# A change to a kernel

A Trainium2 kernel in raw Bass. Each change is traced through the code before it is run; then its result is given, and at the end why.

## The inputs

From the reference program:

~~~python
kernel_name = 'mk_xattn_ffn_d1_seqx_r2_c568e7'
~~~

The reference program's inputs, by name, type and shape:

~~~text
x: float32 [8, 512, 512]
ctx_1024: float32 [8, 512, 512]
L0_xattn_Wq: float32 [512, 512]
L0_xattn_bq: float32 [512]
L0_xattn_Wk: float32 [512, 512]
L0_xattn_bk: float32 [512]
L0_xattn_Wv: float32 [512, 512]
L0_xattn_bv: float32 [512]
L0_xattn_Wo: float32 [512, 512]
L0_xattn_bo: float32 [512]
L0_ffn_w_gate: float32 [1536, 512]
L0_ffn_w_up: float32 [1536, 512]
L0_ffn_w_down: float32 [512, 1536]
~~~

## The kernel

This version passes the check below. Parts that the changes do not touch are left out, as marked.

~~~python
from contextlib import ExitStack
import concourse.bass as bass
import numpy as np
from concourse import mybir
from concourse.alu_op_type import AluOpType as ALU
F32, F16, BF16 = mybir.dt.float32, mybir.dt.float16, mybir.dt.bfloat16
I16, U16 = mybir.dt.int16, mybir.dt.uint16
ACT = mybir.ActivationFunctionType
AXX = mybir.AxisListType.X
P = 128
B, S, E = 8, 512, 512
H, D = 16, 32
I = 1536
C = E // P
ST = S // P
HG = P // D
IC = I // P
BLOCK = 32
EPS = 1e-5
TINY = 1e-12
QMAX_W, QMAX_A = 7.0, 32767.0
X_UP = 16.0
W_UP = 256.0
QK_UP = 8.0
PROJ_DOWN = 1.0 / (X_UP * W_UP)
M_DOWN = 64.0
EXP_SCALE = 1.0 / (float(np.sqrt(D)) * QK_UP * QK_UP)
MASKED = -float(2.0 ** 100)
ROLE_Q = ("hi", "lo", "hi")
ROLE_K = ("hi", "hi", "lo")
KROWS = 3 * D
MROWS = KROWS + 2
PAIRS_LOOPED = 2
class Count:
    def __init__(self, sem):
        self.sem, self.n, self.turn, self.growth = sem, 0, None, 0
    def value(self, back=0):
        assert self.turn is None or self.n > back
        return self.n - back if self.turn is None else self.turn * self.growth + (self.n - back)
    def up(self, k=1):
        self.n += k
        return self.value()
    def enter(self, turn, growth):
        self.turn, self.growth, self.entered = turn, growth, self.n
    def leave(self, turns):
        assert self.n - self.entered == self.growth, (self.sem, self.n - self.entered, self.growth)
        self.turn, self.n = None, self.n + (turns - 1) * self.growth
def wait(eng, count_or_sem, value=None, past=None):
    sem = count_or_sem.sem if isinstance(count_or_sem, Count) else count_or_sem
    if value is None:
        value = count_or_sem.value()
    if not isinstance(value, int) or value > 0:
        eng.wait_ge(sem, value)
        if past and not isinstance(value, int):
            eng.sem_inc(past, 1)
class Batch:
    def __init__(self, c, turn=None):
        self.c, self.turn, self.par = c, turn, c % 2
    def index(self):
        return self.c if self.turn is None else self.turn * 2 + self.c
    def step(self, k):
        return Batch(self.c + k, self.turn)
def weight_stage(nc, wf, attn_w, wf_parts, wa_parts):
    N = IC // 2
    NB = 2 * 512 // BLOCK
    with ExitStack() as ctx:
        def sb(n, s, d):
            return ctx.enter_context(nc.sbuf_tensor("w_" + n, s, d))
# ... lines 69 to 77 left out
        bank = [ctx.enter_context(nc.psum_tensor(f"w_bank{k}", [P, 2, 512], F32)) for k in range(2)]
        def sem(n):
            return ctx.enter_context(nc.semaphore("w_" + n))
# ... lines 81 to 84 left out
        s_hi = sem("hi")
# ... lines 86 to 90 left out
        with nc.Block() as block:
            @block.sync
            def _(sp):
                def load(k, n):
                    sp.dma_start(raw[k][:], wf[n].rearrange("k p c -> p k c")).then_inc(s_in[k], 16)
                def store(k, n):
                    sp.wait_ge(s_lo, n + 1)
                    sp.dma_start(wf_parts[n].rearrange("k p a c -> p k a c"), parts[k][:]).then_inc(s_out[k], 16)
# ... lines 99 to 120 left out
            def _(pool):
                pool.memset(ident[:], 0.0).then_inc(s_id, 1)
                pool.wait_ge(s_id, 1)
                pool.affine_select(out=ident[:], in_=ident[:], compare_op=ALU.not_equal, fill=1.0, base=0,
                                   pattern=[[-1, P]], channel_multiplier=1).then_inc(s_id, 1)
            @block.scalar
            def _(act):
                for m in range(4):
                    act.wait_ge(s_ain[m % 2], 16 * (m // 2 + 1))
                    if m >= 2:
                        act.wait_ge(s_aout[m % 2], 16)
                    act.activation(ap[m % 2][:, 0], aw[m % 2][:], ACT.Copy, scale=W_UP).then_inc(s_ahi, 1)
                def pair(k, n, first):
                    act.wait_ge(s_t, n + 1)
                    if not first:
                        act.wait_ge(s_out[k], n * 8 - k * 8)
                    act.activation(parts[k][:, :, 0], bank[k][:], ACT.Copy, scale=W_UP).then_inc(s_hi, 1)
                pair(0, 0, True)
                pair(1, 1, True)
# ... lines 140 to 143 left out
            def _(dve):
# ... lines 145 to 164 left out
                def low(k, n):
                    dve.wait_ge(s_hi, n + 1)
                    dve.scalar_tensor_tensor(parts[k][:, :, 1], bank[k][:], W_UP, parts[k][:, :, 0],
                                             ALU.mult, ALU.subtract).then_inc(s_lo, 1)
# ... lines 169 to 180 left out
                def pair(k, n, first):
                    pe.wait_ge(s_q, n * 5 + 5)
                    if not first:
                        pe.wait_ge(s_lo, n - 1)
                    for t in range(2):
                        for c in range(C):
                            cols = slice(c * P, (c + 1) * P)
                            last = pe.transpose(bank[k][:, t, cols], deq[k][:, t, cols], ident[:])
                    last.then_inc(s_t, 1)
# ... lines 190 to 194 left out
def attention_stage(nc, x, ctxT, wa_parts, biases, rope, x1, xn2T, peak):
    with ExitStack() as ctx:
        def sb(n, s, d):
            return ctx.enter_context(nc.sbuf_tensor("a_" + n, s, d))
        def sem(n):
            return ctx.enter_context(nc.semaphore("a_" + n))
        W = {m: sb("W" + m, [P, 2, C, E], F16) for m in "qkvo"}
# ... lines 202 to 205 left out
        ct = sb("ct", [P, C, S], F32)
        sum1 = [ct[:, k] for k in range(2)]
        resid = [ct[:, 2 + k] for k in range(2)]
        xp = sb("xp", [P, 2, C, S], F16)
        cp = sb("cp", [P, 2, C, S], F16)
        tmp = sb("tmp", [P, 4, S], F32)
# ... lines 212 to 230 left out
        def ps(n, d=F32):
            return ctx.enter_context(nc.psum_tensor("a_" + n, [P, 512], d))
        proj = [ps(f"proj{k}") for k in range(2)]
# ... lines 234 to 245 left out
        s_evac = sem("proj_evac")
# ... lines 247 to 249 left out
        s_hi, s_lo = sem("hi"), sem("lo")
# ... lines 251 to 255 left out
        s_pv, s_pvread, s_norm = sem("pv"), sem("pv_read"), sem("norm")
# ... lines 257 to 265 left out
            s_norm: 16, s_aohi: 8, s_aolo: 8, s_res[0]: 64, s_res[1]: 64, s_resb: 8, s_x1: 8, s_ln2: 16, s_rstd2: 16,
            s_xn2: 8, s_peak: 10, s_x1out[0]: 64, s_x1out[1]: 64, s_xn2out: 32,
        }
        def run(eng, counts, turn):
            turn(Batch(-2), False, False)
            turn(Batch(-1), False, True)
            turn(Batch(0), False, True)
            turn(Batch(1), True, True)
            with eng.Fori(0, PAIRS_LOOPED) as i:
                for c in counts:
                    c.enter(i, growth[c.sem])
                turn(Batch(2, i), True, True)
                turn(Batch(3, i), True, True)
            for c in counts:
                c.leave(PAIRS_LOOPED)
            turn(Batch(6), True, True)
            turn(Batch(7), True, False)
            turn(Batch(8), True, False)
        def order(b, has_prev, has_next):
            here, n, p, nn = 0 <= b.c < B, b.step(1), b.step(-1), b.step(2)
            has_next_but_one = b.turn is not None or b.c + 2 < B
            def both(g, i):
                return ("exp", b, g, i), ("scores", b, g + 1, i)
            for step in (
                ("x", n),
                *both(0, 0), *both(0, 1), ("out", p, 0), *both(0, 2), *both(0, 3), *both(0, 4),
                ("out", p, 1), ("rows", b, 1), ("pv", b, 0), ("out", p, 2), ("ao_norm", b, 0),
                *both(1, 0), *both(1, 1), ("out", p, 3), ("out_end", p), *both(1, 2), ("ao_parts", b, 0),
                ("k", n, 0), *both(1, 3), *both(1, 4),
                ("k", n, 1), ("rows", b, 2), ("pv", b, 1), ("k", n, 2), ("ao_norm", b, 1),
                *both(2, 0), *both(2, 1), ("k", n, 3), *both(2, 2), ("k_end", n), *both(2, 3),
                ("ao_parts", b, 1), ("xn2", p), ("load", nn), *both(2, 4),
                ("q", n, 0), ("rows", b, 3), ("pv", b, 2), ("q", n, 1), ("ao_norm", b, 2),
                ("exp", b, 3, 0), ("exp", b, 3, 1), ("q", n, 2), ("exp", b, 3, 2), ("exp", b, 3, 3), ("q", n, 3),
                ("exp", b, 3, 4), ("q_end", n), ("ao_parts", b, 2),
                ("pv", b, 3), ("v", n, 0), ("v", n, 1), ("ao_norm", b, 3), ("norm_x", nn), ("v", n, 2),
                ("scores", n, 0, 0), ("scores", n, 0, 1), ("ao_parts", b, 3), ("v", n, 3), ("c_high", nn),
                *(("scores", n, 0, i) for i in range(2, 5)), ("rows", n, 0), ("c_low", nn),
            ):
                if (step[1] is b and here or step[1] is n and has_next or step[1] is p and has_prev
                        or step[1] is nn and has_next_but_one):
                    yield step
        def heads_blocks(pair, transposed):
            a, z = 2 * pair, 2 * pair + 1
            if transposed:
                return [[(a, 0, 0)], [(a, 1, 0), (a, 3, 384)], [(z, 0, 0)], [(z, 1, 0), (z, 3, 384)],
                        [(a, 2, 0), (z, 2, 256)]]
            return [[(a, 3, 0)], [(a, 2, 0), (a, 0, 384)], [(z, 3, 0)], [(z, 2, 0), (z, 0, 384)],
                    [(a, 1, 0), (z, 1, 256)]]
        def two_units(i, transposed):
            return [(u, heads_blocks(u // 5, transposed)[u % 5]) for u in (2 * i, 2 * i + 1)]
        def stack(sp, dst, src, roles, s):
            for j in range(HG):
                for r, role in enumerate(roles):
                    sp.dma_start(dst[r * D:(r + 1) * D, :, j, :],
                                 src[j * D:(j + 1) * D, 0 if role == "hi" else 1, :, :]).then_inc(s, 16)
        s_past = {e: sem(f"past_{e}") for e in ("sp", "pool", "dve", "act")}
        with nc.Block() as block:
            @block.sync
            def _(sp):
                def sp_wait(*what):
                    wait(sp, *what, past=s_past["sp"])
# ... lines 328 to 338 left out
                def load_resid(t, st):
                    sp_wait(x1c)
                    sp.dma_start(resid[st % 2], x[t.index(), st * P:(st + 1) * P, :]).then_inc(s_res[st % 2], 16)
                def turn(b, has_prev, has_next):
                    for kind, t, *arg in order(b, has_prev, has_next):
                        if kind == "load":
# ... lines 345 to 349 left out
                            sp_wait(clo)
                            sp.dma_start(ct[:], ctxT[t.index()].rearrange("(c p) t -> p c t", p=P)).then_inc(s_c, 16)
                        elif kind == "c_low":
                            clo.up()
# ... lines 354 to 386 left out
                        elif kind == "xn2":
                            full.up(ST)
                            sp_wait(s_evac, evac.up(ST))
                            sp.dma_start(xn2T[t.index()], ct[:]).then_inc(s_xn2out, 16)
                            xn2out.up(16)
                run(sp, counts, turn)
# ... lines 393 to 396 left out
            def _(pool):
                def pool_wait(*what):
                    wait(pool, *what, past=s_past["pool"])
# ... lines 400 to 419 left out
                def resid_bias(st):
                    pool_wait(s_res[st % 2], res[st % 2].up(16))
                    pool.tensor_tensor(resid[st % 2], resid[st % 2], b_o[:], ALU.add).then_inc(s_resb, 1)
                def turn(b, has_prev, has_next):
                    for kind, t, *arg in order(b, has_prev, has_next):
# ... lines 425 to 432 left out
                        elif kind in "kq":
                            eo = arg[0]
                            pool_wait(s_rot, rotc.up())
                            pool.tensor_tensor(rot[:, eo % 2], rot[:, eo % 2], sin[:], ALU.mult).then_inc(s_mul, 1)
                        elif kind == "out":
                            if arg[0] == 0:
# ... lines 439 to 451 left out
            @block.scalar
            def _(act):
                full, lo, xn2c, clo = (Count(s) for s in (s_full, s_lo, s_xn2, s_clo))
                tfull, pv, c_in, summ, norm, aolo = (Count(s) for s in (s_tfull, s_pv, s_c, s_sum, s_norm, s_aolo))
                kst, qst = Count(s_kst), Count(s_qst)
                x1out, xn2out = [Count(s) for s in s_x1out], Count(s_xn2out)
                counts = [full, lo, xn2c, clo, tfull, pv, c_in, summ, norm, aolo, kst, qst, *x1out, xn2out]
                act.wait_ge(s_w, 160)
                act.wait_ge(s_dc, 4)
                def high(item):
                    wait(act, s_sum, summ.up())
                    act.activation(qkp[:, 0, item], tmp[:, item], ACT.Copy).then_inc(s_hi, 1)
                def turn(b, has_prev, has_next):
                    for kind, t, *arg in order(b, has_prev, has_next):
                        if kind == "c_high":
                            wait(act, s_c, c_in.up(16))
                            wait(act, full)
                            act.activation(cp[:, 0], ct[:], ACT.Copy, scale=X_UP).then_inc(s_chi, 1)
                        elif kind == "c_low":
                            clo.up()
                        elif kind == "x":
                            for ec in range(C):
                                wait(act, s_full, full.up())
                                wait(act, s_lo, lo.value(3))
                                act.activation(xp[:, 0, ec], proj[ec % 2][:], ACT.Copy, scale=X_UP).then_inc(s_hi, 1)
                                act.activation(tmp[:, ec], proj[ec % 2][:], ACT.Copy, scale=X_UP).then_inc(s_evac, 1)
                                lo.up()
                        elif kind in "kq":
                            bias = b_k if kind == "k" else b_q
                            for eo in arg:
                                wait(act, s_full, full.up())
                                wait(act, s_lo, lo.value(3))
                                act.activation(tmp[:, eo], proj[eo % 2][:], ACT.Identity, bias=bias[:, eo:eo + 1],
                                               scale=PROJ_DOWN * QK_UP).then_inc(s_evac, 1)
                                lo.up()
                                if eo == 2:
                                    wait(act, qst if kind == "k" else kst)
                                if eo >= 2:
                                    high(eo - 2)
                        elif kind in ("k_end", "q_end"):
                            high(2)
                            high(3)
                            (kst if kind == "k_end" else qst).up(192)
                        elif kind == "v":
                            for tb in arg:
                                wait(act, s_full, full.up())
                                act.activation(v[:, tb], proj[tb % 2][:], ACT.Copy, scale=PROJ_DOWN * X_UP).then_inc(s_evac, 1)
                        elif kind == "exp":
                            for u, _ in two_units(arg[1], True):
                                wait(act, s_tfull, tfull.up())
                                if u == 0:
                                    wait(act, pv)
                                act.activation(pt[:, u], sct[u % 2][:], ACT.Exp, scale=EXP_SCALE).then_inc(s_exp, 1)
                        elif kind == "pv":
                            wait(act, s_pv, pv.up())
                            wait(act, aolo)
                            act.activation(att[:], ps_o[:], ACT.Copy).then_inc(s_pvread, 1)
                            act.activation(rden[:], ps_d[:], ACT.Copy).then_inc(s_pvread, 1)
                        elif kind == "ao_parts":
                            g = arg[0]
                            wait(act, s_norm, norm.up(2))
                            act.activation(aop[t.par][:, 0, g], att[:], ACT.Identity,
                                           bias=b_v[:, g:g + 1]).then_inc(s_aohi, 1)
                            aolo.up()
                        elif kind == "out":
                            for st in arg:
                                wait(act, s_full, full.up())
                                wait(act, clo)
                                if st == 0:
                                    wait(act, xn2out)
                                wait(act, x1out[st % 2])
                                if st >= 2:
                                    wait(act, s_xn2, xn2c.value(1))
                                act.activation(sum1[st % 2], proj[st % 2][:], ACT.Copy,
                                               scale=PROJ_DOWN).then_inc(s_evac, 1)
                                x1out[st % 2].up(16)
                                xn2c.up()
                        elif kind == "xn2":
                            for st in range(ST):
                                wait(act, s_full, full.up())
                                for c in x1out:
                                    wait(act, c)
                                act.activation(ct[:, st], proj[st % 2][:], ACT.Copy).then_inc(s_evac, 1)
                            xn2out.up(16)
                run(act, counts, turn)
            @block.vector
            def _(dve):
                x_in, rstdc, ln, xn = Count(s_x), Count(s_rstd), Count(s_ln), Count(s_xn)
                hi, evac, mul, summ, rotc = Count(s_hi), Count(s_evac), Count(s_mul), Count(s_sum), Count(s_rot)
                chi, lo, sfull, sread, mc, minn = (Count(s) for s in (s_chi, s_lo, s_sfull, s_sread, s_m, s_min))
                pvr, norm, aohi, resb = Count(s_pvread), Count(s_norm), Count(s_aohi), Count(s_resb)
                cosc, aolo = Count(s_cos), Count(s_aolo)
                x1c, ln2, rstd2c, xn2c, pk = Count(s_x1), Count(s_ln2), Count(s_rstd2), Count(s_xn2), Count(s_peak)
                counts = [x_in, rstdc, ln, xn, hi, evac, mul, summ, rotc, chi, lo, sfull, sread, mc, minn,
                          pvr, norm, aohi, resb, x1c, ln2, rstd2c, xn2c, pk, aolo, cosc]
                dve.memset(peak[:], 0.0).then_inc(s_dc, 1)
                for k in range(2):
                    dve.memset(ks[k][KROWS:P, :, :, :], M_DOWN)
                dve.wait_ge(s_w, 160)
                for t, up in ((b_q, QK_UP), (b_k, QK_UP), (b_v, X_UP)):
                    dve.tensor_scalar(t[:], t[:], up, None, ALU.mult).then_inc(s_dc, 1)
                def rotate(item):
                    wait(dve, s_evac, evac.up())
                    wait(dve, summ, past=s_past["dve"])
                    dve.stream_shuffle(rot[:, item % 2], tmp[:, item % 4],
                                       [(d + D // 2) % D for d in range(D)]).then_inc(s_rot, 1)
                    rotc.up()
                    wait(dve, s_rot, rotc.value())
                    dve.tensor_tensor(tmp[:, item % 4], tmp[:, item % 4], cos[:], ALU.mult).then_inc(s_cos, 1)
                def rope_sum(item):
                    wait(dve, s_cos, cosc.up())
                    wait(dve, s_mul, mul.up())
                    dve.tensor_tensor(tmp[:, item % 4], tmp[:, item % 4], rot[:, item % 2], ALU.add).then_inc(s_sum, 1)
                    summ.up()
                def low(item, dst):
                    wait(dve, s_hi, hi.up())
                    dve.tensor_tensor(dst[:, 1, item % 4], tmp[:, item % 4], dst[:, 0, item % 4],
                                      ALU.subtract).then_inc(s_lo, 1)
                    lo.up()
                def norm_x1(st):
                    wait(dve, s_rstd2, rstd2c.up(2))
                    dve.tensor_scalar(xt[:, st], sum1[st % 2], mv2[:, st, 0:1], rstd2[:, st:st + 1],
                                      ALU.subtract, ALU.mult).then_inc(s_xn2, 1)
                    xn2c.up()
                def top_x1(st):
                    wait(dve, s_xn2, xn2c.value())
                    wait(dve, s_peak, pk.value())
                    dve.tensor_reduce(peak_b[:, st:st + 1], xt[:, st], AXX, ALU.max,
                                      apply_absolute_value=True).then_inc(s_peak, 1)
                    pk.up()
                def turn(b, has_prev, has_next):
                    for kind, t, *arg in order(b, has_prev, has_next):
# ... lines 584 to 662 left out
                        elif kind == "out":
                            for st in arg:
                                wait(dve, s_evac, evac.up())
                                wait(dve, s_resb, resb.up())
                                dve.tensor_tensor(sum1[st % 2], sum1[st % 2], resid[st % 2], ALU.add).then_inc(s_x1, 1)
                                wait(dve, s_x1, x1c.up())
                                wait(dve, xn2c)
                                dve.bn_stats(stats2[:, st], sum1[st % 2]).then_inc(s_ln2, 1)
                                wait(dve, s_ln2, ln2.up(), past=s_past["dve"])
                                dve.bn_aggr(mv2[:, st], stats2[:, st]).then_inc(s_ln2, 1)
# ... lines 673 to 684 left out
            def _(pe):
# ... lines 686 to 691 left out
                def next_bank():
                    evac.up()
                    wait(pe, s_evac, evac.value(2))
                    return proj[(evac.n - 1) % 2]
                def product(bank, left, right):
                    n = 0
                    for c in range(C):
                        for a, z in ((0, 0), (0, 1), (1, 0)):
                            last = pe.matmul(bank[:], left(a, c), right(z, c), start=n == 0, stop=n == 3 * C - 1)
                            n += 1
                    last.then_inc(s_full, 1)
                def turn(b, has_prev, has_next):
                    for kind, t, *arg in order(b, has_prev, has_next):
# ... lines 705 to 755 left out
                        elif kind == "exp":
# ... lines 757 to 759 left out
                            for _, blocks in two_units(i, True):
                                exp.up()
                                wait(pe, s_exp, exp.value(2))
                                bank = sct[(exp.n - 1) % 2]
                                for j, tb, col in blocks:
# ... lines 765 to 770 left out
                        elif kind == "pv":
                            g = arg[0]
                            wait(pe, exp)
                            wait(pe, pvr)
                            where = {}
# ... lines 776 to 806 left out
T = B
PIECES = 3
CH = IC // PIECES
CW = PIECES * S
RING = 6
RMAX = bass.bass_isa.ReduceOp.max
(X_MAX, X_S, X_INV, X_UNIT, G_MAX, G_S, G_INV, U_MAX, U_S, U_INV, F_MAX, F_UNIT, F_S, F_INV,
 O_MAX, O_UNIT, O_S, O_MUL, TOP, TMP, N_SCALARS) = range(21)
def tiles_in_pairs(eng, counts, growth, turn):
    turn(0, False)
    with eng.Fori(0, T // 2 - 2) as i:
        for c in counts:
            c.enter(i, growth[c.sem])
        turn(i * 2 + 2, False)
    for c in counts:
        c.leave(T // 2 - 2)
    turn(T - 2, True)
def three_pass_product(pe, bank, chunks, left, right):
    n = 0
    for c in range(chunks):
        for a, z in ((0, 0), (0, 1), (1, 0)):
            last = pe.matmul(bank, left(a, c), right(z, c), start=n == 0, stop=n == 3 * chunks - 1)
            n += 1
    return last
class Scalars:
    def __init__(self, dve, table, sem):
        self.dve, self.table, self.sem, self.n = dve, table, sem, 0
    def col(self, k):
        return self.table[:, k:k + 1]
    def after(self, ins):
        ins.then_inc(self.sem, 1)
        self.n += 1
        self.dve.wait_ge(self.sem, self.n)
    def quantisation(self, top, unit, scale, inverse):
        dve, col = self.dve, self.col
        if unit is None:
            self.after(dve.tensor_scalar(col(scale), col(top), 1.0 / QMAX_A, TINY, ALU.mult, ALU.max))
            self.after(dve.reciprocal(col(inverse), col(scale)))
            return
        self.after(dve.tensor_scalar(col(TMP), col(top), col(unit), 1.0 / QMAX_A, ALU.mult, ALU.mult))
        self.after(dve.tensor_scalar(col(scale), col(TMP), TINY, None, ALU.max))
        self.after(dve.reciprocal(col(TMP), col(scale)))
        self.after(dve.tensor_tensor(col(inverse), col(TMP), col(unit), ALU.mult))
def gate_stage(nc, wf, wf_parts, xn2T, x_int, g_raw, table, peak_x, peak_g, w_next):
    NB = 2 * 512 // BLOCK
    W_AT, W_DONE = (0, 3, 6), (2, 5, 8)
    with ExitStack() as ctx:
        def sb(n, s, d):
            return ctx.enter_context(nc.sbuf_tensor("g_" + n, s, d))
        def sem(n):
            return ctx.enter_context(nc.semaphore("g_" + n))
# ... lines 858 to 860 left out
        xp = [sb(f"xp{k}", [P, 2, C, S], F16) for k in range(2)]
        stage = [sb(f"stage{k}", [P, PIECES, S], F32) for k in range(2)]
        top = sb("top", [P, 2 * CH], F32)
        bank = [ctx.enter_context(nc.psum_tensor(f"g_bank{k}", [P, S], F32)) for k in range(RING)]
# ... lines 865 to 869 left out
        wbank = ctx.enter_context(nc.psum_tensor("g_wbank", [P, 2, 512], F32))
# ... lines 871 to 876 left out
        s_int, s_hi, s_lo = sem("int"), sem("hi"), sem("lo")
        s_full, s_evac, s_top, s_peak = sem("full"), sem("evac"), sem("top"), sem("peak")
# ... lines 879 to 883 left out
        with nc.Block() as block:
            @block.sync
            def _(sp):
                def sp_wait(*what):
                    wait(sp, *what, past=s_past["sp"])
                ints, lo, evac, wq = Count(s_int), Count(s_lo), Count(s_evac), Count(s_wq)
                def load_weights(j, tile):
                    for k in range(2):
                        sp.dma_start(wraw[j][:, k], wf[tile + k]).then_inc(s_wraw[j], 16)
                def load(k, t):
                    sp_wait(s_int, ints.value(1))
                    ints.up()
                    sp.dma_start(xn[k][:], xn2T[t]).then_inc(s_x[k], 16)
# ... lines 897 to 904 left out
                def store_parts(k, t):
                    sp_wait(s_lo, lo.up())
                    sp.dma_start(x_int[t], xp[k][:]).then_inc(s_xst[k], 16)
                def turn(t, last):
                    for k in range(2):
# ... lines 910 to 930 left out
            def _(pool):
                pool.memset(ident[:], 0.0).then_inc(s_id, 1)
                pool.wait_ge(s_id, 1)
                pool.affine_select(out=ident[:], in_=ident[:], compare_op=ALU.not_equal, fill=1.0, base=0,
                                   pattern=[[-1, P]], channel_multiplier=1).then_inc(s_id, 1)
                pool.wait_ge(s_ready, 1)
                pool.partition_all_reduce(table[:, X_MAX:X_MAX + 1], table[:, TOP:TOP + 1], P, RMAX).then_inc(s_max, 1)
            @block.scalar
            def _(act):
                ints, full, xst, st, tops = (Count(s_int), Count(s_full), [Count(s) for s in s_xst],
                                             [Count(s) for s in s_st], Count(s_top))
                def high(k):
                    wait(act, s_int, ints.up())
                    wait(act, full)
                    wait(act, xst[k])
                    xst[k].up(16)
                    act.activation(xp[k][:, 0], xi[k][:], ACT.Copy).then_inc(s_hi, 1)
                wt = Count(s_wt)
                def weights_high(t, j):
                    wait(act, s_wt, wt.up(), past=s_past["act"])
                    for k in range(2):
                        act.activation(w_next[:, t * 3 + (2 * j + k), 0].rearrange("p c n -> p (c n)"), wbank[:, k],
                                       ACT.Copy, scale=W_UP).then_inc(s_whi, 1)
                def turn(t, last):
                    for k in range(2):
                        for c in range(CH):
# ... lines 957 to 964 left out
                            for j in range(PIECES):
                                wait(act, s_full, full.up())
                                act.activation(stage[c % 2][:, j], bank[(c * PIECES + j) % RING][:],
                                               ACT.Copy).then_inc(s_evac, 1)
                    weights_high(t, 2)
                high(0)
                tiles_in_pairs(act, [ints, full, *xst, *st, tops, wt], growth, turn)
            @block.vector
            def _(dve):
# ... lines 974 to 981 left out
                def integers(k):
                    wait(dve, s_x[k], x[k].up(16))
                    wait(dve, s_lo, lo.value(1))
                    dve.tensor_scalar(xi[k][:].rearrange("p c (s n) -> p c s n", s=ST),
                                      xn[k][:].rearrange("p s (c n) -> p c s n", c=C),
                                      sc.col(X_INV), None, ALU.mult).then_inc(s_int, 1)
                    wait(dve, s_hi, hi.up())
                    dve.tensor_tensor(xp[k][:, 1], xi[k][:], xp[k][:, 0], ALU.subtract).then_inc(s_lo, 1)
                    lo.up()
                wq, wraw_in, whi, wlo = Count(s_wq), [Count(s) for s in s_wraw], Count(s_whi), Count(s_wlo)
# ... lines 992 to 1008 left out
                def weights_low(t, j):
                    wait(dve, s_whi, whi.up(2))
                    for k in range(2):
                        hi_part, lo_part = (w_next[:, t * 3 + (2 * j + k), a].rearrange("p c n -> p (c n)") for a in range(2))
                        dve.scalar_tensor_tensor(lo_part, wbank[:, k], W_UP, hi_part,
                                                 ALU.mult, ALU.subtract).then_inc(s_wlo, 1)
                    wlo.up(2)
# ... lines 1016 to 1038 left out
            def _(pe):
                lo, evac, wq, wlo = Count(s_lo), Count(s_evac), Count(s_wq), Count(s_wlo)
                pe.wait_ge(s_id, 2)
                def transpose_weights(j):
                    wait(pe, s_wq, wq.up(5))
                    wait(pe, wlo)
                    wlo.up(2)
                    for k in range(2):
                        for c in range(C):
                            cols = slice(c * P, (c + 1) * P)
                            last = pe.transpose(wbank[:, k, cols], wdeq[j][:, k, cols], ident[:])
                    last.then_inc(s_wt, 1)
                def turn(t, last):
                    for k in range(2):
                        wait(pe, s_lo, lo.up())
                        for ic in range(IC):
# ... lines 1055 to 1060 left out
                            three_pass_product(pe, bank[ic % RING][:], C, lambda a, c: w[:, ic, a, c],
                                               lambda z, c: xp[k][:, z, c]).then_inc(s_full, 1)
                    transpose_weights(2)
                tiles_in_pairs(pe, [lo, evac, wq, wlo], growth, turn)
def up_stage(nc, x_int, g_raw, u_raw, table, peak_g, peak_u, peak_f, gq, w):
    with ExitStack() as ctx:
        def sb(n, s, d):
            return ctx.enter_context(nc.sbuf_tensor("u_" + n, s, d))
        def sem(n):
            return ctx.enter_context(nc.semaphore("u_" + n))
        xp = [sb(f"xp{k}", [P, 2, C, S], F16) for k in range(2)]
# ... lines 1072 to 1076 left out
        bank = [ctx.enter_context(nc.psum_tensor(f"u_bank{k}", [P, S], F32)) for k in range(RING)]
# ... lines 1078 to 1081 left out
        s_full, s_evac, s_top, s_peak = sem("full"), sem("evac"), sem("top"), sem("peak")
# ... lines 1083 to 1087 left out
        with nc.Block() as block:
            @block.sync
            def _(sp):
                def sp_wait(*what):
                    wait(sp, *what, past=s_past["sp"])
                evac, gqc = Count(s_evac), Count(s_gq)
                def load_gate(t, c):
                    sp_wait(s_gq, gqc.value(1))
                    gqc.up()
                    sp.dma_start(raw[c % 2][:], g_raw[t, c]).then_inc(s_g[c % 2], 16)
                def turn(t, last):
                    for k in range(2):
                        for c in range(CH):
                            sp_wait(s_evac, evac.up(PIECES))
                            sp.dma_start(u_raw[t + k, c], stage[c % 2][:].rearrange("p a n -> p (a n)")
                                         ).then_inc(s_st[c % 2], 16)
                            if c == 0 and not (last and k):
                                sp.dma_start(xp[1 - k][:], x_int[t + k + 1]).then_inc(s_x[1 - k], 16)
                            if not (last and k and c + 2 >= CH):
                                load_gate(t + k + (c + 2) // CH, (c + 2) % CH)
                sp.dma_start(xp[0][:], x_int[0]).then_inc(s_x[0], 16)
                load_gate(0, 0)
                load_gate(0, 1)
# ... lines 1111 to 1114 left out
            def _(pool):
                pool.wait_ge(s_ready, 1)
                pool.partition_all_reduce(table[:, G_MAX:G_MAX + 1], table[:, TOP:TOP + 1], P, RMAX).then_inc(s_max, 1)
            @block.scalar
            def _(act):
# ... lines 1120 to 1122 left out
                def turn(t, last):
                    for k in range(2):
                        for c in range(CH):
# ... lines 1126 to 1131 left out
                            act.activation(ints, raw[c % 2][:], ACT.Copy,
                                           scale=table[:, G_INV:G_INV + 1]).then_inc(s_gq, 1)
                            for j in range(PIECES):
                                wait(act, s_full, full.up())
                                act.activation(stage[c % 2][:, j], bank[(c * PIECES + j) % RING][:],
                                               ACT.Copy).then_inc(s_evac, 1)
                            wait(act, s_gq, gqc.up())
                            wait(act, s_ftop, ftop.value(1), past=s_past["act"])
                            ftop.up()
                            act.activation(sig[c % 2][:], ints, ACT.Sigmoid,
                                           scale=table[:, G_S:G_S + 1]).then_inc(s_sig, 1)
                tiles_in_pairs(act, [full, tops, ftop, gqc, *st, *g], growth, turn)
            @block.vector
# ... lines 1145 to 1179 left out
            def _(pe):
                x, evac = [Count(s) for s in s_x], Count(s_evac)
                def turn(t, last):
                    for k in range(2):
                        wait(pe, s_x[k], x[k].up(16))
                        for ic in range(IC):
                            evac.up()
                            wait(pe, s_evac, evac.value(RING))
                            three_pass_product(pe, bank[ic % RING][:], C, lambda a, c: w[:, ic, a, c],
                                               lambda z, c: xp[k][:, z, c]).then_inc(s_full, 1)
                tiles_in_pairs(pe, [*x, evac], growth, turn)
def peak_stage(nc, u_raw, table, peak_u, peak_f, peak_o, gq):
    with ExitStack() as ctx:
        def sb(n, s, d):
            return ctx.enter_context(nc.sbuf_tensor("p_" + n, s, d))
        def sem(n):
            return ctx.enter_context(nc.semaphore("p_" + n))
# ... lines 1197 to 1209 left out
        with nc.Block() as block:
            @block.sync
            def _(sp):
                def sp_wait(*what):
                    wait(sp, *what, past=s_past["sp"])
                uqc = Count(s_uq)
                def turn(t, last):
                    for k in range(2):
                        for c in range(CH):
                            sp_wait(s_uq, uqc.value(1))
                            uqc.up()
                            sp.dma_start(raw[c % 2][:], u_raw[t + k, c]).then_inc(s_u[c % 2], 16)
                tiles_in_pairs(sp, [uqc], growth, turn)
            @block.gpsimd
            def _(pool):
                pool.wait_ge(s_ready, 1)
                pool.partition_all_reduce(table[:, U_MAX:U_MAX + 1], table[:, TOP:TOP + 1], P, RMAX).then_inc(s_max, 1)
                pool.wait_ge(s_ready, 2)
                pool.partition_all_reduce(table[:, F_MAX:F_MAX + 1], table[:, TOP:TOP + 1], P, RMAX).then_inc(s_max, 1)
            @block.scalar
            def _(act):
                f, fq, o, u, sigqc, sig_c = Count(s_f), Count(s_fq), Count(s_o), [Count(s) for s in s_u], Count(s_sigq), Count(s_sig)
                act.wait_ge(s_set, 1)
                def sigmoid(t, c):
                    wait(act, fq, past=s_past["act"])
                    act.activation(sig[c % 2][:], gq[:, t, c], ACT.Sigmoid,
                                   scale=table[:, G_S:G_S + 1]).then_inc(s_sig, 1)
                def up_integers(c):
                    wait(act, s_u[c % 2], u[c % 2].up(16))
                    wait(act, s_o, o.value(1))
                    o.up()
                    act.activation(uq[c % 2][:], raw[c % 2][:], ACT.Copy,
                                   scale=table[:, U_INV:U_INV + 1]).then_inc(s_uq, 1)
                def gate_integers(t, c):
                    wait(act, s_f, f.up(), past=s_past["act"])
                    act.activation(gq[:, t, c], sig[c % 2][:], ACT.Copy,
                                   scale=table[:, F_INV:F_INV + 1]).then_inc(s_fq, 1)
                    fq.up()
                def turn(t, last):
                    for n in range(2 * CH):
                        if not last or n < 2 * CH - 1:
                            sigmoid(t + (n + 1) // CH, (n + 1) % CH)
                        gate_integers(t + n // CH, n % CH)
                        up_integers(n % CH)
# ... lines 1254 to 1268 left out
                def gate(t, c):
                    wait(dve, s_sig, sigc.up())
                    wait(dve, s_f, f.value(1))
                    dve.tensor_scalar(sigq[c % 2][:], sig[c % 2][:], 65536.0, None, ALU.mult).then_inc(s_sigq, 1)
                def gate_product(t, c):
                    wait(dve, s_sigq, sigqc.up())
                    dve.tensor_tensor(sig[c % 2][:], gq[:, t, c], sigq[c % 2][:], ALU.mult).then_inc(s_f, 1)
                    f.up()
                def product(t, c):
                    wait(dve, s_fq, fq.up())
                    wait(dve, s_uq, uqc.up())
                    wait(dve, s_top, tops.value(1))
                    dve.tensor_tensor(prod[c % 2][:], gq[:, t, c], uq[c % 2][:], ALU.mult).then_inc(s_o, 1)
                def largest(n):
                    wait(dve, s_o, o.up())
                    dve.tensor_reduce(top[:, n:n + 1], prod[n % 2][:], AXX, ALU.max,
                                      apply_absolute_value=True).then_inc(s_top, 1)
                    tops.up()
# ... lines 1287 to 1304 left out
def down_stage(nc, u_raw, x1, out, table, peak_o, gq, w):
    with ExitStack() as ctx:
        def sb(n, s, d):
            return ctx.enter_context(nc.sbuf_tensor("d_" + n, s, d))
        def sem(n):
            return ctx.enter_context(nc.semaphore("d_" + n))
# ... lines 1311 to 1315 left out
        bank = [ctx.enter_context(nc.psum_tensor(f"d_bank{k}", [P, E], F32)) for k in range(8)]
# ... lines 1317 to 1320 left out
        s_uq, s_oi, s_hi, s_lo, s_pass, s_full, s_y = (sem(n) for n in ("uq", "oi", "hi", "lo", "pass", "full", "y"))
# ... lines 1322 to 1324 left out
        with nc.Block() as block:
            @block.sync
            def _(sp):
                def sp_wait(*what):
                    wait(sp, *what, past=s_past["sp"])
                uqc, y = Count(s_uq), Count(s_y)
                out_c = [Count(s) for s in s_out]
                def load(t, c):
                    sp_wait(s_uq, uqc.value(1))
                    uqc.up()
                    sp.dma_start(raw[c % 2][:], u_raw[t, c]).then_inc(s_u[c % 2], 16)
                def chunks(t, last_tile):
                    for c in range(CH):
                        if not (last_tile and c == CH - 1):
                            load(t + (c + 1) // CH, (c + 1) % CH)
                def rows(t):
                    for st in range(ST):
                        sp_wait(out_c[st % 2])
                        out_c[st % 2].up(16)
                        sp.dma_start(res[st % 2][:], x1[t, st * P:(st + 1) * P, :]).then_inc(s_r[st % 2], 16)
                        sp_wait(s_y, y.up())
                        sp.dma_start(out[t, st * P:(st + 1) * P, :], res[st % 2][:]).then_inc(s_out[st % 2], 16)
                def turn(t, last):
                    for k in range(2):
                        if not (last and k):
                            chunks(t + k + 1, last)
                        rows(t + k)
# ... lines 1352 to 1357 left out
            def _(pool):
                pool.wait_ge(s_ready, 1)
                pool.partition_all_reduce(table[:, O_MAX:O_MAX + 1], table[:, TOP:TOP + 1], P, RMAX).then_inc(s_max, 1)
            @block.scalar
            def _(act):
                u, oi_c, passed, full = [Count(s) for s in s_u], Count(s_oi), Count(s_pass), Count(s_full)
                def up_integers(c):
                    wait(act, s_u[c % 2], u[c % 2].up(16))
                    wait(act, oi_c)
                    act.activation(uq[c % 2][:], raw[c % 2][:], ACT.Copy,
                                   scale=table[:, U_INV:U_INV + 1]).then_inc(s_uq, 1)
                def high(c):
                    wait(act, s_oi, oi_c.up())
                    if c < CH - 1:
                        wait(act, s_pass, passed.value(CH - 2))
                        passed.up()
                    else:
                        wait(act, full)
                        full.up(ST)
                    act.activation(op[:, c, 0].rearrange("p a n -> p (a n)"), oi[c % 2][:], ACT.Copy).then_inc(s_hi, 1)
                def turn(t, last):
                    for k in range(2):
                        for c in range(CH):
                            if not (last and k and c == CH - 1):
                                up_integers((c + 1) % CH)
                            high(c)
# ... lines 1384 to 1394 left out
                def integers(t, c):
                    wait(dve, s_uq, uqc.up())
                    wait(dve, lo)
                    dve.scalar_tensor_tensor(oi[c % 2][:], gq[:, t, c], sc.col(O_MUL), uq[c % 2][:],
                                             ALU.mult, ALU.mult).then_inc(s_oi, 1)
                def chunks(t, last_tile):
                    for c in range(CH):
                        if not (last_tile and c == CH - 1):
                            integers(t + (c + 1) // CH, (c + 1) % CH)
                        wait(dve, s_hi, hi.up())
                        dve.tensor_tensor(op[:, c, 1].rearrange("p a n -> p (a n)"), oi[c % 2][:],
                                          op[:, c, 0].rearrange("p a n -> p (a n)"), ALU.subtract).then_inc(s_lo, 1)
                        lo.up()
                def rows(t):
                    for st in range(ST):
                        wait(dve, s_full, full.up())
                        wait(dve, s_r[st % 2], r[st % 2].up(16))
                        dve.scalar_tensor_tensor(res[st % 2][:], bank[(full.n - 1) % 8][:], sc.col(O_S),
                                                 res[st % 2][:], ALU.mult, ALU.add).then_inc(s_y, 1)
                        y.up()
                def turn(t, last):
                    for k in range(2):
                        if not (last and k):
                            chunks(t + k + 1, last)
                        rows(t + k)
# ... lines 1420 to 1447 left out
def block_program(nc, x, ctxT, wf, attn_w, b_qkv, b_o, rope, out):
    def scratch(name, shape, dtype):
        return nc.dram_tensor("scratch_" + name, shape, dtype, kind="Internal").ap()
# ... lines 1451 to 1457 left out
    with ExitStack() as ctx:
        def sb(name, shape, dtype):
            return ctx.enter_context(nc.sbuf_tensor(name, shape, dtype))
# ... lines 1461 to 1472 left out
def rope_tables():
    inv = (np.float32(1.0) / np.float32(10000.0) ** (np.arange(0, D, 2, dtype=np.float32) / np.float32(D))).astype(np.float32)
    angle = inv[:, None] * np.arange(S, dtype=np.float32)[None, :]
    cos, sin = np.cos(angle), np.sin(angle)
    return np.stack([np.tile(cos, (2 * HG, 1)), np.tile(np.concatenate([-sin, sin]), (HG, 1))]).astype(np.float32)
def kernel(**inputs):
# ... lines 1479 to 1493 left out
    args = [nc.dram_tensor(k, v.shape, mybir.dt.from_np(v.dtype), kind="ExternalInput").ap() for k, v in arrays.items()]
    out = nc.dram_tensor("out", (B, S, E), F32, kind="ExternalOutput").ap()
# ... lines 1496 to 1499 left out
~~~

## The check

Each version is built for the chip and then run in the instruction-level simulator with its race detector on. The run must end, and the outputs must be finite and agree with the reference within bounds. A version can fail by a data race, a semaphore race, a deadlock, NaN or inf, wrong values, a read of memory that it has not written, or a refusal by the build. The simulator fills memory that was never written with NaN and refuses most reads of bytes that still belong to an earlier tile. The race detector takes semaphore waits and drains, with what follows from them, as order. Queue order serves between TensorE's matmuls and transposes, except in the row-tile case below; on another engine it does not order a compute instruction's write after an earlier compute instruction's read, whatever the distance. It also counts as data races, when nothing orders them, two engines on one PSUM bank and 32-partition quadrant, reads included; two matmuls from different row tiles of one tiling mode into one bank and quadrant; and two Pool instructions in which different Q7 cores both read or both write the same 16 partitions, the cores being counted from each operand's start partition. A wait on an engine's compute instruction covers its earlier compute instructions. Most reads of SBUF or PSUM bytes last written under another tensor's name are refused, padding included.

## Change 1, to the kernel above

~~~diff
--- before.py
+++ after.py
@@ -287,20 +287,19 @@
             def both(g, i):
                 return ("exp", b, g, i), ("scores", b, g + 1, i)
             for step in (
-                ("x", n),
-                *both(0, 0), *both(0, 1), ("out", p, 0), *both(0, 2), *both(0, 3), *both(0, 4),
-                ("out", p, 1), ("rows", b, 1), ("pv", b, 0), ("out", p, 2), ("ao_norm", b, 0),
-                *both(1, 0), *both(1, 1), ("out", p, 3), ("out_end", p), *both(1, 2), ("ao_parts", b, 0),
-                ("k", n, 0), *both(1, 3), *both(1, 4),
-                ("k", n, 1), ("rows", b, 2), ("pv", b, 1), ("k", n, 2), ("ao_norm", b, 1),
-                *both(2, 0), *both(2, 1), ("k", n, 3), *both(2, 2), ("k_end", n), *both(2, 3),
-                ("ao_parts", b, 1), ("xn2", p), ("load", nn), *both(2, 4),
-                ("q", n, 0), ("rows", b, 3), ("pv", b, 2), ("q", n, 1), ("ao_norm", b, 2),
-                ("exp", b, 3, 0), ("exp", b, 3, 1), ("q", n, 2), ("exp", b, 3, 2), ("exp", b, 3, 3), ("q", n, 3),
-                ("exp", b, 3, 4), ("q_end", n), ("ao_parts", b, 2),
-                ("pv", b, 3), ("v", n, 0), ("v", n, 1), ("ao_norm", b, 3), ("norm_x", nn), ("v", n, 2),
-                ("scores", n, 0, 0), ("scores", n, 0, 1), ("ao_parts", b, 3), ("v", n, 3), ("c_high", nn),
-                *(("scores", n, 0, i) for i in range(2, 5)), ("rows", n, 0), ("c_low", nn),
+                *both(0, 0), *both(0, 1), ("c_high", n), ("x", n), *both(0, 2), ("c_low", n), *both(0, 3),
+                ("out", p, 0), *both(0, 4), ("out", p, 1), ("rows", b, 1), ("out", p, 2), ("pv", b, 0),
+                *both(1, 0), *both(1, 1), ("out", p, 3), ("out_end", p), *both(1, 2), ("ao_norm", b, 0),
+                ("k", n, 0), ("k", n, 1), *both(1, 3), ("ao_parts", b, 0), *both(1, 4), ("k", n, 2),
+                ("rows", b, 2), ("pv", b, 1),
+                *both(2, 0), *both(2, 1), ("k", n, 3), *both(2, 2), ("ao_norm", b, 1), ("k_end", n), ("q", n, 0),
+                ("xn2", p), ("load", nn), *both(2, 3), ("ao_parts", b, 1), *both(2, 4),
+                ("q", n, 1), ("rows", b, 3), ("q", n, 2), ("pv", b, 2),
+                ("exp", b, 3, 0), ("exp", b, 3, 1), ("norm_x", nn), ("q", n, 3), ("exp", b, 3, 2),
+                ("exp", b, 3, 3), ("q_end", n), ("ao_norm", b, 2), ("exp", b, 3, 4), ("ao_parts", b, 2),
+                ("pv", b, 3), ("v", n, 0), ("v", n, 1), ("ao_norm", b, 3),
+                ("scores", n, 0, 0), ("scores", n, 0, 1), ("ao_parts", b, 3),
+                *(("scores", n, 0, i) for i in range(2, 5)), ("v", n, 2), ("rows", n, 0), ("v", n, 3),
             ):
                 if (step[1] is b and here or step[1] is n and has_next or step[1] is p and has_prev
                         or step[1] is nn and has_next_but_one):
@@ -473,15 +472,15 @@
                             for ec in range(C):
                                 wait(act, s_full, full.up())
                                 wait(act, s_lo, lo.value(3))
-                                act.activation(xp[:, 0, ec], proj[ec % 2][:], ACT.Copy, scale=X_UP).then_inc(s_hi, 1)
-                                act.activation(tmp[:, ec], proj[ec % 2][:], ACT.Copy, scale=X_UP).then_inc(s_evac, 1)
+                                act.activation(xp[:, 0, ec], proj[(full.n - 1) % 2][:], ACT.Copy, scale=X_UP).then_inc(s_hi, 1)
+                                act.activation(tmp[:, ec], proj[(full.n - 1) % 2][:], ACT.Copy, scale=X_UP).then_inc(s_evac, 1)
                                 lo.up()
                         elif kind in "kq":
                             bias = b_k if kind == "k" else b_q
                             for eo in arg:
                                 wait(act, s_full, full.up())
                                 wait(act, s_lo, lo.value(3))
-                                act.activation(tmp[:, eo], proj[eo % 2][:], ACT.Identity, bias=bias[:, eo:eo + 1],
+                                act.activation(tmp[:, eo], proj[(full.n - 1) % 2][:], ACT.Identity, bias=bias[:, eo:eo + 1],
                                                scale=PROJ_DOWN * QK_UP).then_inc(s_evac, 1)
                                 lo.up()
                                 if eo == 2:
@@ -495,7 +494,7 @@
                         elif kind == "v":
                             for tb in arg:
                                 wait(act, s_full, full.up())
-                                act.activation(v[:, tb], proj[tb % 2][:], ACT.Copy, scale=PROJ_DOWN * X_UP).then_inc(s_evac, 1)
+                                act.activation(v[:, tb], proj[(full.n - 1) % 2][:], ACT.Copy, scale=PROJ_DOWN * X_UP).then_inc(s_evac, 1)
                         elif kind == "exp":
                             for u, _ in two_units(arg[1], True):
                                 wait(act, s_tfull, tfull.up())
@@ -522,7 +521,7 @@
                                 wait(act, x1out[st % 2])
                                 if st >= 2:
                                     wait(act, s_xn2, xn2c.value(1))
-                                act.activation(sum1[st % 2], proj[st % 2][:], ACT.Copy,
+                                act.activation(sum1[st % 2], proj[(full.n - 1) % 2][:], ACT.Copy,
                                                scale=PROJ_DOWN).then_inc(s_evac, 1)
                                 x1out[st % 2].up(16)
                                 xn2c.up()
@@ -531,7 +530,7 @@
                                 wait(act, s_full, full.up())
                                 for c in x1out:
                                     wait(act, c)
-                                act.activation(ct[:, st], proj[st % 2][:], ACT.Copy).then_inc(s_evac, 1)
+                                act.activation(ct[:, st], proj[(full.n - 1) % 2][:], ACT.Copy).then_inc(s_evac, 1)
                             xn2out.up(16)
                 run(act, counts, turn)
             @block.vector
~~~

### Trace

1. The diff, hunk by hunk.
   - Hunk 1 rewrites the step list in `order`. `c_high`/`c_low` move from `nn` at the end of a turn to `n` near its start. `x` moves behind `both(0, 1)`. `q 0` moves ahead of `xn2 p`. `norm_x nn` moves up beside `exp b 3`. `q_end n` moves ahead of `exp b 3 4`. `v n 2` and `v n 3` move to the end around `rows n 0`. The buffers concerned are ct, cp, xp, xt, tmp, v, att and the proj banks.
   - Hunk 2 makes ScalarE read `proj[(full.n - 1) % 2]` for x and for k/q.
   - Hunk 3 does this for v, hunk 4 for out, hunk 5 for xn2.
   - No shape, dtype, semaphore or allocation changes.

2. Is each step still executed equally often? `c_high`/`c_low` on `nn` ran for nn = 0..7, in turns -2..5. On `n`, with `has_next`, they run in turns -1..6, again for batches 0..7. Turn -2 has `has_next` False and emits only load 0 and norm_x 0. Turns 7 and 8 have `has_next` False. Inside `Fori` each turn emits one of each, so two per trip as before, and the `leave` assertion sees the same growth for those counts. Every other step keeps its tag and appears once.

3. Does the new proj index match TensorE? `next_bank` does `evac.up()` and returns `proj[(evac.n - 1) % 2]`. TensorE fills banks in issue order, and ScalarE does `full.up()` per tile in the same order. In a middle turn the tiles are x 0-3, out 0-3, k 0-3, q 0, xn2 0-3, q 1-3, v 0-3: 24 tiles. Starting at full.n = 0 mod 24, q 0 is tile 13 and uses bank 0. xn2 st 0..3 are tiles 14..17, banks 1, 0, 1, 0. q 1 is tile 18, bank 1.
   - The old `proj[st % 2]` would read the wrong bank for xn2; the new index follows.
   - A `Fori` trip adds 48, which is even, so the fixed parity holds across trips. Turns without out/xn2 or without x/k/q/v drop whole groups of four and keep parity.

4. Can ScalarE read a bank while TensorE writes it? ScalarE waits `s_full` first, and TensorE waits `evac.value(2)` before reuse. For x, the hi copy precedes the tmp copy on ScalarE and `s_evac` sits on the second, so both reads are covered. No two engines meet in one bank here.

5. ct: `load nn` fills it in turn b for b+2. Turn b+1 runs `c_high n` with `wait(act, s_c, c_in.up(16))`, where n is b+2, the right batch. Then `c_low n`, then `out p 0`, which overwrites ct[:, 0:2] as sum1. Is the overwrite held? `out` does `wait(act, clo)`, and ScalarE has executed `clo.up()` at `c_low n`, earlier in the list. VectorE's low pass uses the high copy (`chi` is among its counts), so it also orders ScalarE's own ct read before the write. The next ct load has `sp_wait(clo)`, with this turn's `c_low` counted. In turn 8 no load or `c_low` occurs, and `out` still has `wait(act, xn2out)`.

6. cp: `c_high n` overwrites cp[:, 0], which the previous batch's k and v products read. `wait(act, full)` carries the count through `v n 3`, now the last step of the preceding turn. That closes it for the moved v tiles. cp[:, 1] follows through `s_chi`.

7. xp and tmp: x, k, q keep their mutual order, so tmp slots run 0..3 in sequence. Before `q 0`, `lo.value(3)` asks for lows up to item k 0, which is the previous user of slot 0. With xn2 between q 0 and q 1 nothing else enters tmp, since xn2 writes ct. `k_end` still precedes `q 0`, so `high(2)` and `high(3)` come first.

8. pt and v: exp u 0 waits `pv`. In the new list pv b 0, 1, 2 precede exp of groups 1, 2, 3, and pv b 3 precedes the next turn's exp. v is overwritten from `v n 0`, after ScalarE's step pv b 3 waited `s_pv`. `v n 3` ends the turn, and TensorE's pv n 0 waits for exps that ScalarE issues later, which covers the v write.

9. att and rden: `pv` on ScalarE waits `aolo`. ao_parts b 0 precedes pv b 1, ao_parts b 1 precedes pv b 2, ao_parts b 2 precedes pv b 3, and ao_parts b 3 precedes the turn's end. Each ao_norm stands before its ao_parts, so `norm.up(2)` asks for work already earlier in VectorE's list.

10. Rows: `rows b 1`, `2`, `3` follow the last scores of their group and precede its first exp. `rows n 0` follows `scores n 0 4`. Dependencies run forward in the common list, which argues against a cycle. `q 2` waits `kst`, whose stack belongs to `k_end`, earlier on the SP queue.

11. xt: norm_x nn follows load nn, and x n next turn precedes out p, whose `norm_x1` overwrites xt. VectorE's x lows wait `s_hi`, and ScalarE waited `s_full` for those transposes, so the reads are done.

12. Does `q_end n` ahead of `exp b 3 4` overwrite queries still in use? The constructors of the stacks and the SP lines for `q_end` are left out. `ks[k]` has two buffers, and the size of the query stack is not printed. Likewise the counting of evac by SP and VectorE for q 0 before xn2 is left out; `full.up(ST)` and `evac.up(ST)` are printed for xn2 only. These remain open; no printed line shows a fault.

13. Weighing: the printed waits close cp, xp, tmp, pt, v and proj, and the ct accesses traced in step 5. The riskiest new access is ScalarE's xn2 read between q 0 and q 1, closed by `proj[(full.n - 1) % 2]` after `wait(act, s_full, full.up())`. The residual risk is a data race through the unseen stack or evac lines. The forecast is a pass.

Verdict before the run: it passes the check (chance of passing: 75 in 100).

### Result

The version passed the check.

## Why change 1 passed

A near version failed with a data race:

~~~text
PsumBankConflict: PSUM bank conflict (core 0): PE WRITE(a_proj0) and the earlier Activation READ(a_proj0) both use PSUM bank 0, partitions 0-31, and nothing orders them: the earlier instruction is Activation instruction #174 and engine PE is only synchronized with Activation instructions through #173.
Prior Instruction I-1714 : ACT Activation wait:S[a_x1_out1]>=32 out=[dt.float32@a_ct_set:[[2048, 128], [1, 512]]] in=[dt.float32@a_proj0_set:[[512, 128], [1, 512]], 0, 1, 0] func=ActivationFunctionType.Copy  update:S[a_proj_evac]++1
[cut]
~~~

From that version to this one (the hunks that bear on the fault; 4 others are left out):

~~~diff
--- before.py
+++ after.py
@@ -531,5 +531,5 @@
                                 for c in x1out:
                                     wait(act, c)
-                                act.activation(ct[:, st], proj[st % 2][:], ACT.Copy).then_inc(s_evac, 1)
+                                act.activation(ct[:, st], proj[(full.n - 1) % 2][:], ACT.Copy).then_inc(s_evac, 1)
                             xn2out.up(16)
                 run(act, counts, turn)
~~~

The place most easily broken is the proj bank that ScalarE reads for `xn2 p`. The new order puts the single tile `q n 0` in front of the four `xn2` tiles. TensorE picks banks by running count, `return proj[(evac.n - 1) % 2]`: x, out and k take 12 tiles, q 0 is the thirteenth and uses bank 0, so xn2's st 0..3 use banks 1, 0, 1, 0. ScalarE now reads `proj[(full.n - 1) % 2]`, the same count.

The near version kept `proj[st % 2]` there: 0, 1, 0, 1. Its message shows the prior instruction reading a_proj0 into a_ct under the wait `S[a_x1_out1]>=32`, which fits an even st of batch 0's xn2, likely st 0. TensorE's next tile goes to a_proj0 after `wait(pe, s_evac, evac.value(2))`, which reaches Activation #173, while the mistaken read is #174. With the indices matched, that wait covers the bank's last reader.

The rule that decides comes from the message and the Trainium skill's PSUM page: two engines must not be in one bank and quadrant unordered. For x, k, q, v and out the old and new indices give equal banks, because each starts at an even count or, for q 1..3, resumes with the same parity.

On a chip. No chip run of this version is shown, and a pass in the simulator leaves that open.

The trace in hindsight. The forecast was right. Step 3 decided it, predicting that the old `proj[st % 2]` reads xn2's wrong bank, as the near run shows; step 4 supplied the wait.

Step 3 has one false premise: "Starting at full.n = 0 mod 24". Turns -1 and 0 give 16 tiles each, so turn 1 starts at 32, which is 8 mod 24. The parity conclusion stands, since 32 is even. Step 5 overstates one write: as sum1, the step `out p 0` overwrites only `ct[:, 0]`, and `out p 1` takes `ct[:, 1]` behind the same `wait(act, clo)`, so its conclusion stands too.

Step 10's placing of the k stack on SP, step 11's transposes and step 12's stack and evac questions rested on left-out lines. The pass settles step 12's doubts for the simulator only. Resid's DMA into `ct[:, 2 + k]` after the moved `c_low` was not traced; its issue point is left out.

To carry over. When a reordered schedule puts an odd number of tiles ahead of a group in a two-bank PSUM ring, recount which bank the producer's running counter gives each tile and check that every consumer's index follows that count rather than its own loop index.
